# A change to a kernel

A Trainium2 kernel in raw Bass. Each change is traced through the code before it is run; then its result is given, and at the end why.

## The inputs

From the reference program:

~~~python
kernel_name = 'mk_lm_tower_d1_tok_ids1024_r4_835627'
~~~

The reference program's inputs, by name, type and shape:

~~~text
x: int32 [4, 512]
L0_tok_weight: float32 [256, 50257]
L0_tok_bias: float32 [256]
L0_attn_Wq: float32 [256, 128]
L0_attn_Wk: float32 [256, 128]
L0_attn_Wv: float32 [256, 256]
L0_attn_Wgk1: float32 [256, 16]
L0_attn_Wgk2: float32 [16, 128]
L0_attn_bgk2: float32 [128]
L0_attn_Wg: float32 [256, 256]
L0_attn_gnw: float32 [16]
L0_attn_Wo: float32 [256, 256]
L0_ffn_wq: float32 [256, 256]
L0_ffn_wk: float32 [256, 256]
L0_ffn_wv: float32 [256, 256]
L0_ffn_wo: float32 [256, 256]
L0_ffn_w_router: float32 [256, 8]
L0_ffn_wg: float32 [8, 256, 704]
L0_ffn_wu: float32 [8, 256, 704]
L0_ffn_wd: float32 [8, 704, 256]
L0_ffn_g1: float32 [256]
L0_ffn_g2: float32 [256]
~~~

## The kernel

This version passes the check below. Parts that the changes do not touch are left out, as marked.

~~~python
from contextlib import ExitStack
import numpy as np
import concourse.bass as bass
from concourse import mybir
ALU = mybir.AluOpType
ACT = mybir.ActivationFunctionType
AX = mybir.AxisListType
F32 = mybir.dt.float32
F16 = mybir.dt.float16
I32 = mybir.dt.int32
P = 128
B, T, D = 4, 512, 256
KC = D // P
TT = T // P
NT = B * TT
# ... lines 16 to 21 left out
UH, U = 8, B * H // 8
# ... lines 23 to 100 left out
class Order:
    def __init__(self, eng, sem):
        self.eng, self.sem, self.n = eng, sem, 0
    def after(self, ins):
        self.n += 1
        ins.then_inc(self.sem, 1)
        self.eng.wait_ge(self.sem, self.n)
def linear_attention(nc, ctx, s):
# ... lines 109 to 137 left out
    oT = lambda k: ps[:, 4 + k, :]
    v_of = lambda t: vz[:, t, :, 0:4:3, :]
    names = ["h", "mv", "rstd", "xn", "xTp", "xT", "z1p", "z1", "gkp", "qp", "kp", "vp", "v", "gp", "th", "sg",
             "zb", "lsig", "ls", "dout", "exps", "kst", "qx", "ksTp", "ksT", "ap", "att", "used", "sp", "sadd",
             "oT", "sq", "msp", "ln", "rinv", "og", "yp", "dve", "act", "pool"]
    sem = {n: ctx.enter_context(nc.semaphore("gla_" + n)) for n in names}
    block = ctx.enter_context(nc.Block())
    @block.gpsimd
    def _(eng):
        eng.wait_ge(s.const_in, 32)
        o = Order(eng, sem["pool"])
        for b in range(B):
# ... lines 150 to 160 left out
    def _(eng):
        eng.wait_ge(s.const_in, 32)
        o = Order(eng, sem["act"])
# ... lines 164 to 198 left out
        for b in range(B):
            decays(b)
            for k in range(KC):
                eng.wait_ge(sem["oT"], b + 1)
                if b:
                    eng.wait_ge(sem["yp"], b * 2)
                eng.activation(ogT[:, k, :], oT(k), ACT.Square).then_inc(sem["sq"], 1)
            if b + 1 < B:
# ... lines 207 to 209 left out
    def _(eng):
# ... lines 211 to 242 left out
        def chunks(b):
# ... lines 244 to 285 left out
            m.then_inc(sem["oT"], 1)
# ... lines 287 to 302 left out
        for b in range(B):
            chunks(b)
            eng.wait_ge(sem["att"], (b + 1) * TT * G)
            if b + 1 < B:
                transposes(b + 1)
            mean_squares(b)
            if b + 1 < B:
# ... lines 310 to 313 left out
    def _(eng):
        eng.wait_ge(s.const_in, 32)
        o = Order(eng, sem["dve"])
# ... lines 317 to 386 left out
        def chunks(b):
            for t in range(TT):
# ... lines 389 to 405 left out
                if b + 1 < B and t == 1:
                    moments(b + 1)
                if b + 1 < B and t == 2:
                    layernorm(b + 1)
        def normalise(b):
            for k in range(KC):
                eng.wait_ge(sem["rinv"], b * KC + k + 1)
                o.after(eng.scalar_tensor_tensor(ogT[:, k, :], oT(k), s.gnw_half, ogT[:, k, :], ALU.mult, ALU.mult))
# ... lines 414 to 423 left out
        for b in range(B):
# ... lines 425 to 429 left out
            if b + 1 < B:
                gate_bias(b + 1)
            normalise(b)
        add_outputs(B - 1)
def softmax_attention(nc, ctx, s):
# ... lines 435 to 438 left out
    oT = ar.take(KC, T)
    nT = oT
# ... lines 441 to 448 left out
    pT = ar.take(2, 10 * P)
    oq = ar.take(T)
    mx = ar.take(TT, UH)
    rden = ar.take(TT, 4)
    stats, mv, rn = ar.take(TT, 6), ar.take(B, TT, 2), ar.take(B, 2, TT)
    ssq, r2 = ar.take(TT), ar.take(TT)
    junk = ar.take(D)
    stage = ar.take(2, HID)
    ps, c = s.psum, s.const
    OUT, TAIL, MAXB, STK = 3, 4, 5, 7
    FILLS = []
    for t in range(TT):
        n = min(UH // 2, TT // (t + 1))
        FILLS.append([range(h + odd, h + 2 * n, 2) for h in range(0, UH, 2 * n) for odd in range(2)])
    BEFORE = [sum(len(f) for f in FILLS[:t]) for t in range(TT + 1)]
    filling = lambda u, t, k: u * BEFORE[TT] + BEFORE[t] + k
    half_of = lambda t, i: range(i * len(FILLS[t]) // 2, (i + 1) * len(FILLS[t]) // 2)
    at = {0: 0, 1: 4, 3: 7, 2: 8}
    names = ["mv", "rn", "n1", "n1Tp", "n1T", "pj", "va", "qkr", "rope", "hi", "stk", "sTp", "stT", "mp", "mx",
             "neg", "s2Tp", "q2T", "pp", "exp", "pv", "oq", "oqTp", "on", "oTp", "oT", "yp", "x", "g", "ssq",
             "r2", "n2", "nTp", "nT", "lp", "lg", "split", "w0", "w1", "dve", "act", "pool"]
    sem = {n: ctx.enter_context(nc.semaphore("att_" + n)) for n in names}
    block = ctx.enter_context(nc.Block())
    has_next = lambda u: u + 1 < U
    new_sequence = lambda u: u >= 0 and u % 2 == 0 and u // 2 + 1 < B
    closing = lambda u: u >= 2 and u % 2 == 0
    routing_turn = lambda u: u >= 3 and u % 2
    @block.gpsimd
    def _(eng):
        o = Order(eng, sem["pool"])
        def split(n):
            eng.wait_ge(sem[f"w{n % 2}"], 16 * (n // 2 + 1))
            w, w16 = stage[:, n % 2, :], (s.wg, s.wu)[n % 2]
            o.after(eng.tensor_scalar(w, w, W_SCALE, None, ALU.mult))
            o.after(eng.tensor_copy(w16[:, n // 2, 0, :], w))
            eng.tensor_tensor(w16[:, n // 2, 1, :], w, w16[:, n // 2, 0, :], ALU.subtract).then_inc(sem["split"], 1)
        def norm_factors(b):
            eng.wait_ge(sem["mv"], b + 1)
            eng.tensor_scalar(rn[:, b, 0, :], mv[:, b, :, 1], 1e-5, None, ALU.add).then_inc(sem["pool"], 1)
            eng.tensor_scalar(rn[:, b, 1, :], mv[:, b, :, 1], 1.0 + 1e-6, 1e-11, ALU.mult, ALU.add)\
               .then_inc(sem["pool"], 1)
            o.n += 2
            eng.wait_ge(sem["pool"], o.n)
            r = rn[:, b].rearrange("p a t -> p (a t)")
            eng.tensor_tensor(r, r, c("powers")[:, 0:2 * TT], ALU.pow).then_inc(sem["rn"], 1)
        def rms_factors(b):
            eng.wait_ge(sem["ssq"], (b + 1) * TT)
            o.after(eng.tensor_scalar(r2, ssq, 1.0 / D, 1e-6, ALU.mult, ALU.add))
            eng.tensor_tensor(r2, r2, c("powers")[:, 0:TT], ALU.pow).then_inc(sem["r2"], 1)
        chunks = iter(range(2 * X * KC))
        def splits(n):
            for _ in range(n):
                split(next(chunks))
        norm_factors(0)
        for u in range(-1, U):
            splits(1 if u in (-1, U - 1) else 2)
            if new_sequence(u):
                norm_factors(u // 2 + 1)
            splits(1 if u in (-1, U - 1) else 2)
            if closing(u):
                rms_factors(u // 2 - 1)
        rms_factors(B - 1)
    @block.sync
    def _(eng):
        def store_tokens(b):
            eng.wait_ge(sem["n2"], (b + 1) * TT)
            eng.dma_start(s.tokens[b * TT * P:(b + 1) * TT * P, :].rearrange("(t p) d -> p t d", p=P),
                          s.n2[:, b * TT:(b + 1) * TT, :]).then_inc(s.tokens_out, 16)
        for n in range(2 * X * KC):
            if n >= 2:
                eng.wait_ge(sem["split"], n - 1)
            eng.dma_start(stage[:, n % 2, :], s.wgu_dram[n % 2][n // 2]).then_inc(sem[f"w{n % 2}"], 16)
            if n in (18, 26):
                store_tokens((n - 18) // 8)
        store_tokens(2)
        for b in range(3):
            eng.wait_ge(s.tokens_out, 16 * (b + 1))
            eng.wait_ge(sem["nTp"], (b + 1) * KC)
            for n in (2 * b, 2 * b + 1):
                s.load_down(eng, n)
# ... lines 529 to 535 stand in the diff
        def v_and_high(u, t):
            n = u * TT + t
            eng.wait_ge(sem["qkr"], n + 1)
            if u >= 2:
                eng.wait_ge(sem["pv"], (u - 1) * UH)
            hv = lambda a: a.rearrange("p (h d) -> p h d", d=HD)
            eng.activation(vh[:, u % 2, t, :, 0:HD], hv(ps[:, MAXB + t % 2, 2 * UH * HD:3 * UH * HD]), ACT.Copy)\
               .then_inc(sem["va"], 1)
            eng.wait_ge(sem["rope"], n + 1)
            if u:
                eng.wait_ge(sem["s2Tp"], u * 2)
            two = lambda a: a.rearrange("p h (j d) -> p h j d", d=HD)
            q, k = hv(qk[:, t % 2, 0:UH * HD]), hv(qk[:, t % 2, UH * HD:2 * UH * HD])
            eng.activation(two(sq[:, t, :, 0:2 * HD]), spread(q, 2, 2), ACT.Copy, scale=HD ** -0.5)\
               .then_inc(sem["hi"], 1)
            eng.activation(two(sk[:, t, :, 0:3 * HD])[:, :, 0:3:2, :], spread(k, 2, 2), ACT.Copy)\
               .then_inc(sem["hi"], 1)
        def stacks_out(u, t):
            eng.wait_ge(sem["sTp"], u * TT + t + 1)
            both = ps[:, STK, :].bitcast(F16).rearrange("p (s a n) -> p s a n", s=2, n=P)
            for i, dst in enumerate((qT, kT)):
                eng.activation(dst[:, u % 2, :, t * P:(t + 1) * P], both[:, i], ACT.Copy).then_inc(sem["stT"], 1)
        def shifted_q_out(u, ts):
            for t in ts:
                eng.wait_ge(sem["s2Tp"], u * 2 + t // 2 + 1)
                two = ps[:, (TAIL, STK)[t // 2], :].bitcast(F16).rearrange("p (s a n) -> p s a n", s=2, n=P)
                eng.activation(qT[:, u % 2, :, t * P:(t + 1) * P], two[:, t % 2], ACT.Copy).then_inc(sem["q2T"], 1)
        def exponentials(u, h):
            n = u * UH + h
            eng.wait_ge(sem["pp"], n + 1)
            if n >= 2:
                eng.wait_ge(sem["pv"], n - 1)
            src = ps[:, 0:3, :].rearrange("p a n -> p (a n)")[:, 0:10 * P]
            eng.activation(pT[:, n % 2, :], src, ACT.Exp).then_inc(sem["exp"], 1)
        def quad_out(quad):
            eng.wait_ge(sem["pv"], 4 * (quad + 1))
            if quad:
                eng.wait_ge(sem["oqTp"], quad)
            eng.activation(oq, ps[:, OUT, :], ACT.Copy).then_inc(sem["oq"], 1)
        def tail_out(name, b, k):
            eng.wait_ge(sem[name + "p"], b * KC + k + 1)
            if name == "oT" and b:
                eng.wait_ge(sem["lp"], b)
            if name == "nT":
                eng.wait_ge(sem["yp"], (b + 1) * 2)
            eng.activation(oT[:, k, :], ps[:, TAIL, :], ACT.Copy).then_inc(sem[name], 1)
        def squares(b):
            eng.wait_ge(sem["g"], (b + 1) * 2)
            for t in range(TT):
                eng.activation(junk, x[:, t, :], ACT.Square, accum_out=ssq[:, t:t + 1]).then_inc(sem["ssq"], 1)
                eng.wait_ge(sem["ssq"], b * TT + t + 1)
        def turn(u):
            def step(h):
                if u >= 0:
                    exponentials(u, h)
            step(0)
            if u >= 1:
                quad_out(2 * u - 1)
            step(1)
            if has_next(u):
                v_and_high(u + 1, 0)
                v_and_high(u + 1, 1)
            step(2)
            if has_next(u):
                stacks_out(u + 1, 0)
            if closing(u):
                tail_out("oT", u // 2 - 1, 0)
            step(3)
            if has_next(u):
                stacks_out(u + 1, 1)
            if closing(u):
                tail_out("oT", u // 2 - 1, 1)
            if routing_turn(u):
                tail_out("nT", (u - 3) // 2, 0)
            step(4)
            if u >= 0:
                quad_out(2 * u)
            if routing_turn(u):
                tail_out("nT", (u - 3) // 2, 1)
            if has_next(u):
                v_and_high(u + 1, 2)
                v_and_high(u + 1, 3)
            step(5)
            if has_next(u):
                stacks_out(u + 1, 2)
            step(6)
            if has_next(u):
                stacks_out(u + 1, 3)
            step(7)
            if new_sequence(u):
                n1_out(u // 2 + 1, 0)
            if closing(u):
                squares(u // 2 - 1)
            if new_sequence(u):
# ... lines 630 to 642 stand in the diff
    @block.tensor
    def _(eng):
        eng.wait_ge(s.att_w_in, s.att_w_n - 1)
        def n1_up(b, k):
            eng.wait_ge(sem["n1"], (b + 1) * TT)
            if k:
                eng.wait_ge(sem["n1T"], b * KC + k)
            elif b:
                eng.wait_ge(sem["stT"], 2 * (2 * b) * TT)
            for t in range(TT):
                m = eng.transpose(ps[:, STK, t * P:(t + 1) * P], s.n2[:, b * TT + t, k * P:(k + 1) * P], c("ident"))
            m.then_inc(sem["n1Tp"], 1)
        def project(u, t):
            n = u * TT + t
            if t == 0:
                eng.wait_ge(sem["n1T"], (u // 2 + 1) * KC)
                if u:
                    eng.wait_ge(sem["mx"], filling(u, 0, 0))
            if t >= 2:
                eng.wait_ge(sem["va"], n - 1)
            w = s.wqkv.rearrange("p k (j g n) -> p k j g n", j=3, g=2)
            for k in range(KC):
                m = eng.matmul(ps[:, MAXB + t % 2, 0:3 * UH * HD], n1T[:, k, t * P:(t + 1) * P],
                               w[:, k, :, u % 2, :], start=k == 0, stop=k == KC - 1)
            m.then_inc(sem["pj"], 1)
        def stack_up(u, t):
            n = u * TT + t
            eng.wait_ge(sem["stk"], n + 1)
            if t:
                eng.wait_ge(sem["stT"], 2 * n)
            for i, stack in enumerate((sq, sk)):
                for a in range(UH // 2):
                    at_word = (i * UH // 2 + a) * P // 2
                    m = eng.transpose(ps[:, STK, at_word:at_word + P // 2].bitcast(F16),
                                      stack[:, t, 2 * a:2 * a + 2, :].rearrange("p h d -> p (h d)"), s.ident16)
            m.then_inc(sem["sTp"], 1)
        def max_scores(u, t, ks):
            eng.wait_ge(sem["stT"], 2 * (u * TT + t + 1))
            for k in ks:
                n, width = filling(u, t, k), (t + 1) * P
                if t == 0 and k < 2:
                    eng.wait_ge(sem["va"], (u + 1) * TT)
                else:
                    eng.wait_ge(sem["mx"], n - 1)
                for i, h in enumerate(FILLS[t][k]):
                    rows, out = slice(h % 2 * ST, (h % 2 + 1) * ST), ps[:, MAXB + k % 2, i * width:(i + 1) * width]
                    eng.matmul(out, qT[rows, u % 2, h // 2, t * P:(t + 1) * P], kT[rows, u % 2, h // 2, 0:width],
                               start=True, stop=True, skip_group_check=True)
                    m = eng.matmul(out[:, t * P:], s.ident16, s.future_k, start=False, stop=True,
                                   skip_group_check=True)
                m.then_inc(sem["mp"], 1)
        def shifted_q(u, ts):
            for t in ts:
                eng.wait_ge(sem["neg"], u * TT + t + 1)
                if t == 0:
                    eng.wait_ge(sem["stT"], 2 * (u + 1) * TT)
                    eng.wait_ge(sem["n1T"], min((u + 1) // 2 + 1, B) * KC)
                for a in range(UH // 2):
                    at_word = (t % 2 * UH // 2 + a) * P // 2
                    m = eng.transpose(ps[:, (TAIL, STK)[t // 2], at_word:at_word + P // 2].bitcast(F16),
                                      sq[:, t, 2 * a:2 * a + 2, :].rearrange("p h d -> p (h d)"), s.ident16)
                if t % 2:
                    m.then_inc(sem["s2Tp"], 1)
        def scores(u, h):
            n = u * UH + h
            rows = slice((h % 2) * ST, (h % 2 + 1) * ST)
            if n:
                eng.wait_ge(sem["exp"], n)
            spot = lambda kt, w: ps[:, at[kt] // 4, at[kt] % 4 * P:(at[kt] % 4 + w) * P]
            for kt in range(TT):
                eng.matmul(spot(kt, TT - kt), kT[rows, u % 2, h // 2, kt * P:(kt + 1) * P],
                           qT[rows, u % 2, h // 2, kt * P:T], start=kt != 3, stop=True, skip_group_check=True)
            for kt in range(TT):
                m = eng.matmul(spot(kt, 1), s.ident16, s.future_q, start=False, stop=True, skip_group_check=True)
            m.then_inc(sem["pp"], 1)
        def weighted_values(u, h):
            n, j = u * UH + h, h % 4
            eng.wait_ge(sem["exp"], n + 1)
            if j == 0 and n:
                eng.wait_ge(sem["oq"], n // 4)
            for kt in range(TT):
                m = eng.matmul(ps[32 * j:32 * j + 32, OUT, kt * P:T],
                               va[:, u % 2, kt, h * (HD + 1):h * (HD + 1) + 32],
                               pT[:, n % 2, at[kt] * P:(at[kt] + TT - kt) * P],
                               start=kt == 0, stop=True, skip_group_check=True)
            m.then_inc(sem["pv"], 1)
        def queries_back(quad):
            eng.wait_ge(sem["oq"], quad + 1)
            if quad:
                eng.wait_ge(sem["on"], quad)
            for t in range(TT):
# ... lines 734 to 740 stand in the diff
                m = eng.transpose(ps[:, TAIL, t * P:(t + 1) * P], heads[:, t, k * P:(k + 1) * P], c("ident"))
            m.then_inc(sem["oTp"], 1)
        def output_projection(b, i):
            eng.wait_ge(sem["oT"], (b + 1) * KC)
            for t in (2 * i, 2 * i + 1):
                for k in range(KC):
                    m = eng.matmul(ps[:, TAIL, (t % 2) * D:(t % 2 + 1) * D], oT[:, k, t * P:(t + 1) * P],
                                   s.wo[:, k, :], start=k == 0, stop=k == KC - 1)
            m.then_inc(sem["yp"], 1)
        def n2_up(b, k):
            eng.wait_ge(sem["n2"], (b + 1) * TT)
            if k:
                eng.wait_ge(sem["nT"], b * KC + k)
            for t in range(TT):
                m = eng.transpose(ps[:, TAIL, t * P:(t + 1) * P], s.n2[:, b * TT + t, k * P:(k + 1) * P], c("ident"))
            m.then_inc(sem["nTp"], 1)
        def router(b):
            eng.wait_ge(sem["nT"], (b + 1) * KC)
            for t in range(TT):
                for k in range(KC):
                    m = eng.matmul(ps[:, TAIL, t * X:(t + 1) * X], nT[:, k, t * P:(t + 1) * P], s.wr[:, k, :],
                                   start=k == 0, stop=k == KC - 1)
            m.then_inc(sem["lp"], 1)
        def turn(u):
            last = (u - 3) // 2
            def step(h):
                if u >= 0:
                    if h < UH - 1:
                        scores(u, h + 1)
                    weighted_values(u, h)
            if has_next(u):
                project(u + 1, 0)
            if u >= 0:
                eng.wait_ge(sem["q2T"], (u + 1) * TT)
                scores(u, 0)
            if has_next(u):
                project(u + 1, 1)
            step(0)
            if u >= 1:
# ... lines 780 to 785 stand in the diff
                project(u + 1, 2)
                project(u + 1, 3)
            step(2)
            if closing(u):
                heads_up(u // 2 - 1, 1)
            if routing_turn(u):
                eng.wait_ge(sem["on"], 2 * u)
                n2_up(last, 0)
            if has_next(u):
                stack_up(u + 1, 1)
            step(3)
            if closing(u):
                output_projection(u // 2 - 1, 0)
            if routing_turn(u):
                n2_up(last, 1)
            if has_next(u):
                max_scores(u + 1, 0, half_of(0, 0))
            step(4)
            if has_next(u):
                max_scores(u + 1, 0, half_of(0, 1))
            if u >= 0:
                if closing(u):
                    eng.wait_ge(sem["g"], (u // 2 - 1) * 2 + 1)
                if routing_turn(u):
                    eng.wait_ge(sem["nT"], (last + 1) * KC)
                queries_back(2 * u)
            if has_next(u):
                stack_up(u + 1, 2)
                max_scores(u + 1, 1, half_of(1, 0))
            step(5)
            if has_next(u):
                max_scores(u + 1, 1, half_of(1, 1))
            if closing(u):
                eng.wait_ge(sem["on"], 2 * u + 1)
                output_projection(u // 2 - 1, 1)
            if routing_turn(u):
                eng.wait_ge(sem["on"], 2 * u + 1)
                router(last)
            if has_next(u):
                stack_up(u + 1, 3)
                max_scores(u + 1, 2, half_of(2, 0))
            step(6)
            if new_sequence(u):
                n1_up(u // 2 + 1, 0)
            if has_next(u):
                max_scores(u + 1, 2, half_of(2, 1))
            step(7)
            if has_next(u):
                max_scores(u + 1, 3, half_of(3, 0))
            if new_sequence(u):
                n1_up(u // 2 + 1, 1)
            if has_next(u):
                if u >= 0:
                    eng.wait_ge(sem["on"], 2 * u + 1)
                if closing(u):
                    eng.wait_ge(sem["g"], (u // 2) * 2)
                if routing_turn(u):
                    eng.wait_ge(sem["lg"], last + 1)
# ... lines 844 to 858 stand in the diff
            output_projection(B - 1, i)
        eng.wait_ge(sem["g"], B * 2)
        for k in range(KC):
            n2_up(B - 1, k)
        router(B - 1)
    @block.vector
    def _(eng):
        eng.wait_ge(s.att_w_in, s.att_w_n - 1)
        o = Order(eng, sem["dve"])
        v3 = lambda a: a.rearrange("p (h d) -> p h d", d=HD)
        half = HD // 2
        def moments(b):
            for t in range(TT):
                eng.bn_stats(stats[:, t, :], s.h[:, b * TT + t, :]).then_inc(sem["dve"], 1)
            o.n += TT
            eng.wait_ge(sem["dve"], o.n)
            for t in range(TT):
                m = eng.bn_aggr(mv[:, b, t, :], stats[:, t, :])
                if t < TT - 1:
                    m.then_inc(sem["dve"], 1)
            o.n += TT - 1
            m.then_inc(sem["mv"], 1)
            eng.wait_ge(sem["mv"], b + 1)
            eng.wait_ge(sem["dve"], o.n)
        def normalised(b, factor, out, done):
            for t in range(TT):
                eng.tensor_scalar(out[:, t, :], s.h[:, b * TT + t, :], mv[:, b, t, 0:1], rn[:, b, factor, t:t + 1],
                                  ALU.subtract, ALU.mult).then_inc(sem[done], 1)
        def rmsnormed(b):
            eng.wait_ge(sem["rn"], b + 1)
            normalised(b, 1, s.n2[:, b * TT:(b + 1) * TT, :], "n1")
        def rotate(u, t):
            n = u * TT + t
            eng.wait_ge(sem["pj"], n + 1)
            if n >= 2:
                eng.wait_ge(sem["hi"], 2 * (n - 1))
            qkp = v3(ps[:, MAXB + t % 2, 0:2 * UH * HD])
            cos, sin = (c(name)[:, t * HD:(t + 1) * HD] for name in ("cos", "sin"))
            o.after(eng.tensor_tensor(v3(qk[:, t % 2]), qkp, spread(cos, 1, 2 * UH), ALU.mult))
            o.after(eng.tensor_tensor(v3(rot)[:, :, 0:half], qkp[:, :, half:HD], spread(sin[:, 0:half], 1, 2 * UH),
                                      ALU.mult))
            eng.tensor_tensor(v3(rot)[:, :, half:HD], qkp[:, :, 0:half], spread(sin[:, half:HD], 1, 2 * UH),
                              ALU.mult).then_inc(sem["qkr"], 1)
            eng.wait_ge(sem["qkr"], n + 1)
            eng.tensor_tensor(qk[:, t % 2], qk[:, t % 2], rot, ALU.add).then_inc(sem["rope"], 1)
            eng.wait_ge(sem["rope"], n + 1)
        def low_halves(u, t):
            n = u * TT + t
            eng.wait_ge(sem["hi"], 2 * n + 2)
            o.after(eng.memset(sq[:, t, :, 3 * HD:3 * HD + 1], 0.0))
            o.after(eng.scalar_tensor_tensor(sq[:, t, :, 2 * HD:3 * HD], v3(qk[:, t % 2, 0:UH * HD]), HD ** -0.5,
                                             sq[:, t, :, 0:HD], ALU.mult, ALU.subtract))
            eng.tensor_tensor(sk[:, t, :, HD:2 * HD], v3(qk[:, t % 2, UH * HD:2 * UH * HD]), sk[:, t, :, 0:HD],
                              ALU.subtract).then_inc(sem["stk"], 1)
            eng.wait_ge(sem["stk"], n + 1)
        def maxima(u, t, ks):
            for k in ks:
                n, hs = filling(u, t, k), FILLS[t][k]
                eng.wait_ge(sem["mp"], n + 1)
                of_heads = ps[:, MAXB + k % 2, 0:len(hs) * (t + 1) * P].rearrange("p (h n) -> p h n", h=len(hs))
                eng.tensor_reduce(mx[:, t, hs.start:hs.stop:2], of_heads, AX.X, ALU.max).then_inc(sem["mx"], 1)
            if ks.stop == len(FILLS[t]):
                eng.wait_ge(sem["mx"], n + 1)
                eng.wait_ge(sem["sTp"], u * TT + t + 1)
                eng.tensor_scalar(sq[:, t, :, 3 * HD:3 * HD + 1], mx[:, t, :].unsqueeze(2), -1.0, None, ALU.mult)\
                   .then_inc(sem["neg"], 1)
                eng.wait_ge(sem["neg"], u * TT + t + 1)
        def divided(quad):
            eng.wait_ge(sem["oqTp"], quad + 1)
            out = ps[:, TAIL, :].rearrange("p (t h d) -> p t h d", t=TT, h=4)
            o.after(eng.reciprocal(rden.unsqueeze(3), out[:, :, :, HD:HD + 1]))
            if quad >= 4:
                eng.wait_ge(sem["oTp"], quad // 4 * KC)
            q = quad % 4
            hq = heads[:, :, q * 4 * HD:(q + 1) * 4 * HD].rearrange("p t (h d) -> p t h d", h=4)
            eng.tensor_tensor(hq, out[:, :, :, 0:HD], spread(rden, 3, HD), ALU.mult).then_inc(sem["on"], 1)
            eng.wait_ge(sem["on"], quad + 1)
        def layernormed(b):
            eng.wait_ge(sem["ssq"], b * TT)
            normalised(b, 0, x, "x")
        def add_attention(b, i):
            eng.wait_ge(sem["yp"], b * 2 + i + 1)
            eng.wait_ge(sem["x"], (b + 1) * TT)
            x2 = x[:, 2 * i:2 * i + 2, :]
            eng.tensor_tensor(x2, x2, ps[:, TAIL, :].rearrange("p (t d) -> p t d", t=2), ALU.add)\
               .then_inc(sem["g"], 1)
            eng.wait_ge(sem["g"], b * 2 + i + 1)
        def n2_and_h(b):
            hb = s.h[:, b * TT:(b + 1) * TT, :]
            o.after(eng.tensor_tensor(hb, hb, x, ALU.add))
            eng.wait_ge(sem["r2"], b + 1)
            for t in range(TT):
                eng.scalar_tensor_tensor(s.n2[:, b * TT + t, :], x[:, t, :], r2[:, t:t + 1], s.g2,
                                         ALU.mult, ALU.mult).then_inc(sem["n2"], 1)
            eng.wait_ge(sem["n2"], (b + 1) * TT)
        def logits(b):
            eng.wait_ge(sem["lp"], b + 1)
            eng.tensor_copy(s.logits[:, b * TT:(b + 1) * TT, :],
                            ps[:, TAIL, 0:TT * X].rearrange("p (t x) -> p t x", t=TT)).then_inc(sem["lg"], 1)
        def turn(u):
            if has_next(u):
                rotate(u + 1, 0)
                rotate(u + 1, 1)
            if u >= 1:
                divided(2 * u - 1)
            if has_next(u):
                low_halves(u + 1, 0)
                low_halves(u + 1, 1)
            if routing_turn(u):
                n2_and_h((u - 3) // 2)
            if new_sequence(u):
                moments(u // 2 + 1)
            if has_next(u):
                rotate(u + 1, 2)
                rotate(u + 1, 3)
            if closing(u):
                layernormed(u // 2 - 1)
            if closing(u):
                add_attention(u // 2 - 1, 0)
            if has_next(u):
                maxima(u + 1, 0, half_of(0, 0))
                low_halves(u + 1, 2)
                low_halves(u + 1, 3)
                maxima(u + 1, 0, half_of(0, 1))
            if new_sequence(u):
                rmsnormed(u // 2 + 1)
            if has_next(u):
                maxima(u + 1, 1, half_of(1, 0))
            if u >= 0:
                divided(2 * u)
            if has_next(u):
                maxima(u + 1, 1, half_of(1, 1))
                maxima(u + 1, 2, half_of(2, 0))
            if closing(u):
                add_attention(u // 2 - 1, 1)
            if has_next(u):
                maxima(u + 1, 2, half_of(2, 1))
                maxima(u + 1, 3, half_of(3, 0))
            if routing_turn(u):
# ... lines 998 to 1003 stand in the diff
            m = eng.tensor_scalar(s.wqkv[:, k, :], s.wqkv[:, k, :], s.g1[:, k:k + 1], None, ALU.mult)
            if k < KC - 1:
                o.after(m)
        m.then_inc(s.att_w_in, 1)
        o.after(eng.memset(sq[:, :, :, 3 * HD:ST], 0.0))
        o.after(eng.memset(sk[:, :, :, 3 * HD:ST], 0.0))
        o.after(eng.memset(sk[:, :, :, 3 * HD:3 * HD + 1], 1.0))
        for u in range(2):
            o.after(eng.memset(va[:, u, :, UH * (HD + 1):VW], 0.0))
            o.after(eng.memset(vh[:, u, :, :, HD:HD + 1], 1.0))
# ... lines 1014 to 1020 stand in the diff
        logits(B - 1)
def routing(nc, ctx, s):
    ar = Arena(s.scratch, s.scratch_words)
    ar.at = s.wd_words
    tx = lambda: ar.take(NT, X)
    eq, one1, one2, lg2, both, pref, tot = (tx() for _ in range(7))
    m1, m2, pick, w1s, w2s = (ar.take(NT) for _ in range(5))
    incl, excl, tot_e = ar.take(X, NT), ar.take(X, NT), ar.take(X, NT)
    n_t, end_t = ar.take(X), ar.take(X)
    free = Arena(s.wqkv[:, :, :].rearrange("p k n -> p (k n)"), KC * 3 * D)
    slot, col, row = ar.take(TOP, NT), ar.take(TOP, NT), ar.take(TOP, NT)
    slot_i, col_i = (ar.take(TOP * NT).bitcast(I32).rearrange("p (i t) -> p i t", i=TOP) for _ in range(2))
    in_row = ar.take(TOP * NT, P, dtype=F16)
    in_tile = free.take(TOP * NT, XT, dtype=F16)
    cmp_t, own = free.take(XT, X), free.take(XT)
    token1, second, spare = (free.take(XT) for _ in range(3))
    tiles_i = ar.tensor[:, ar.at:ar.at + X].bitcast(I32)
    ps, c = s.psum, s.const
    names = ["both", "cnt", "in", "src", "e", "we", "dve", "pad", "scaled", "hi", "lo_dve", "lo_pool"]
    sem = {n: ctx.enter_context(nc.semaphore("route_" + n)) for n in names}
    block = ctx.enter_context(nc.Block())
    @block.vector
    def _(eng):
        o = Order(eng, sem["dve"])
        eng.wait_ge(s.tokens_out, 16 * 3)
        for n in range(DQ - 1, STAGES, DQ):
            eng.memset(s.stage[HC[-1][1]:P, n, DC - 1, :], 0.0).then_inc(sem["pad"], 1)
        thirds = iter(range(DQ - 1, X * DQ, DQ))
        def low_parts(k):
            for _ in range(k):
                n = next(thirds)
                eng.wait_ge(sem["hi"], n + 1)
                eng.scalar_tensor_tensor(s.wd[:, n * DC:(n + 1) * DC, 1, :], s.stage[:, n % STAGES], W_SCALE,
                                         s.wd[:, n * DC:(n + 1) * DC, 0, :], ALU.mult, ALU.subtract)\
                   .then_inc(sem["lo_dve"], 1)
        def first_of_the_largest(values, top, onehot):
            o.after(eng.tensor_reduce(top, values, AX.X, ALU.max))
            o.after(eng.tensor_tensor(eq, values, spread(top, 2, X), ALU.is_equal))
            o.after(eng.tensor_tensor(eq, eq, spread(c("rank8"), 1, NT), ALU.mult))
            o.after(eng.tensor_reduce(pick, eq, AX.X, ALU.max))
            o.after(eng.tensor_tensor(onehot, eq, spread(pick, 2, X), ALU.is_equal))
        lg = s.logits[:, :, :]
        first_of_the_largest(lg, m1, one1)
        o.after(eng.scalar_tensor_tensor(lg2, one1, -3e38, lg, ALU.mult, ALU.add))
        first_of_the_largest(lg2, m2, one2)
        eng.tensor_tensor(both, one1, one2, ALU.add).then_inc(sem["both"], 1)
        eng.tensor_tensor(w2s, m2, m1, ALU.subtract).then_inc(sem["e"], 1)
        low_parts(2)
        eng.wait_ge(sem["we"], 1)
        o.after(eng.tensor_scalar(w1s, w2s, 1.0, None, ALU.add))
        o.after(eng.reciprocal(s.w[:, 0, :], w1s))
        o.after(eng.tensor_tensor(s.w[:, 1, :], w2s, s.w[:, 0, :], ALU.mult))
        eng.wait_ge(sem["cnt"], 1)
        o.after(eng.tensor_copy(pref, ps[:, 0, 0:NT * X].rearrange("p (t e) -> p t e", e=X)))
        o.after(eng.tensor_copy(tot_e, ps[:, 1, 0:NT * X].rearrange("p (t e) -> p e t", e=X)))
        o.after(eng.tensor_tensor_scan(incl.rearrange("p e t -> p (e t)"), c("ereset"),
                                       tot_e.rearrange("p e t -> p (e t)"), 0.0, ALU.mult, ALU.add))
        o.after(eng.tensor_tensor(excl, incl, tot_e, ALU.subtract))
        o.after(eng.tensor_scalar(tiles_i, incl[:, :, NT - 1], P - 1.0, None, ALU.add))
        o.after(eng.tensor_scalar(tiles_i, tiles_i, 7, None, ALU.arith_shift_right))
        o.after(eng.tensor_copy(n_t, tiles_i))
        low_parts(1)
        o.after(eng.tensor_tensor_scan(end_t, c("ones")[:, 0:X], n_t, 0.0, ALU.mult, ALU.add))
        o.after(eng.tensor_tensor(cmp_t, spread(end_t, 1, XT), spread(c("count")[:, 0:XT], 2, X), ALU.is_le))
        o.after(eng.tensor_reduce(own, cmp_t, AX.X, ALU.add))
        o.after(eng.tensor_scalar(s.expert[:, :], own, X - 1.0, None, ALU.min))
        o.after(eng.tensor_tensor(n_t, end_t, n_t, ALU.subtract))
        o.after(eng.tensor_scalar(n_t, n_t, float(P), None, ALU.mult))
        o.after(eng.tensor_tensor(excl, excl, spread(n_t, 2, NT), ALU.add))
        o.after(eng.tensor_tensor(pref, pref, excl.rearrange("p e t -> p t e"), ALU.add))
        low_parts(1)
        for i, onehot in enumerate((one1, one2)):
            o.after(eng.tensor_tensor(lg2, onehot, pref, ALU.mult))
            o.after(eng.tensor_reduce(slot[:, i, :], lg2, AX.X, ALU.add))
        o.after(eng.tensor_copy(slot_i, slot))
        o.after(eng.tensor_scalar(col_i, slot_i, 7, None, ALU.arith_shift_right))
        o.after(eng.tensor_copy(col, col_i))
        o.after(eng.scalar_tensor_tensor(row, col, -float(P), slot, ALU.mult, ALU.add))
        flat = lambda a: a.rearrange("p i t -> p (i t)")
        o.after(eng.tensor_tensor(in_tile, spread(c("count")[:, 0:XT], 1, TOP * NT), spread(flat(col), 2, XT),
# ... lines 1101 to 1146 left out
        eng.wait_ge(sem["both"], 1)
# ... lines 1148 to 1165 left out
def experts(nc, ctx, s):
# ... lines 1167 to 1178 left out
    sem = {n: ctx.enter_context(nc.semaphore("exp_" + n)) for n in names}
    block = ctx.enter_context(nc.Block())
    def turns(tile, eng):
# ... lines 1182 to 1187 left out
        for j in range(2 * pairs + 3, XT):
            tile(j, j % 2, (j + 1) // 2 + 1, last=j == XT - 1)
    @block.gpsimd
    def _(eng):
        eng.wait_ge(s.tokens_out, 16 * B)
# ... lines 1193 to 1210 left out
    def _(eng):
# ... lines 1212 to 1230 left out
        def tile(j, r, nth, first=False, last=False):
# ... lines 1232 to 1247 left out
            if not last:
# ... lines 1249 to 1255 left out
            if last:
# ... lines 1257 to 1262 left out
    def _(eng):
# ... lines 1264 to 1267 left out
        def tile(j, r, nth, first=False, last=False):
# ... lines 1269 to 1274 left out
            if not last:
# ... lines 1276 to 1283 left out
    def _(eng):
# ... lines 1285 to 1293 left out
        def tile(j, r, nth, first=False, last=False):
# ... lines 1295 to 1301 left out
            if not last:
# ... lines 1303 to 1310 left out
            if last:
                result(j, r, j // 2)
        turns(tile, eng)
def combine(nc, ctx, s, out):
# ... lines 1315 to 1317 left out
    back = [ctx.enter_context(nc.semaphore(f"comb_back{b}")) for b in range(B)]
# ... lines 1319 to 1331 left out
    def _(eng):
        for b in range(B):
# ... lines 1334 to 1342 left out
def build(nc, a, out):
    s = Shared()
    with ExitStack() as ctx:
        sb = lambda name, shape, dt=F32: ctx.enter_context(nc.sbuf_tensor(name, shape, dt))
        sem = lambda name: ctx.enter_context(nc.semaphore(name))
        s.psum = ctx.enter_context(nc.psum_tensor("psum", [P, 8, 512], F32))
# ... lines 1349 to 1392 left out
        s.rows_in = [sem(f"rows_in{b}") for b in range(B)]
# ... lines 1394 to 1451 left out
def kernel(**inputs):
# ... lines 1453 to 1478 left out
    return r.results[0]["out_y"].reshape(B, T, D)
~~~

## The check

Each version is built for the chip and then run in the instruction-level simulator with its race detector on. The run must end, and the outputs must be finite and agree with the reference within bounds. A version can fail by a data race, a semaphore race, a deadlock, NaN or inf, wrong values, a read of memory that it has not written, or a refusal by the build. The simulator fills memory that was never written with NaN and refuses most reads of bytes that still belong to an earlier tile.

## Change 1, to the kernel above

~~~diff
--- before.py
+++ after.py
@@ -529,7 +529,6 @@
         store_tokens(3)
     @block.scalar
     def _(eng):
-        o = Order(eng, sem["act"])
         def n1_out(b, k):
             eng.wait_ge(sem["n1Tp"], b * KC + k + 1)
             eng.activation(n1T[:, k, :], ps[:, STK, :], ACT.Copy).then_inc(sem["n1T"], 1)
@@ -630,13 +629,14 @@
                 n1_out(u // 2 + 1, 1)
             if has_next(u):
                 shifted_q_out(u + 1, range(TT))
+            else:
+                tail_out("oT", B - 1, 0)
         for k in range(KC):
             n1_out(0, k)
         for u in range(-1, U):
             turn(u)
         quad_out(2 * U - 1)
-        for k in range(KC):
-            tail_out("oT", B - 1, k)
+        tail_out("oT", B - 1, 1)
         squares(B - 1)
         for k in range(KC):
             tail_out("nT", B - 1, k)
@@ -734,7 +734,7 @@
                 m = eng.transpose(ps[:, TAIL, t * P:(t + 1) * P], oq[:, t * P:(t + 1) * P], c("ident"))
             m.then_inc(sem["oqTp"], 1)
         def heads_up(b, k):
-            eng.wait_ge(sem["on"], 4 * (b + 1))
+            eng.wait_ge(sem["on"], 4 * b + 2 * (k + 1))
             if k:
                 eng.wait_ge(sem["oT"], b * KC + k)
             for t in range(TT):
@@ -780,6 +780,7 @@
                 queries_back(2 * u - 1)
             step(1)
             if closing(u):
+                eng.wait_ge(sem["on"], 2 * u)
                 heads_up(u // 2 - 1, 0)
             if has_next(u):
                 stack_up(u + 1, 0)
@@ -844,15 +845,17 @@
                 shifted_q(u + 1, (0, 1))
                 max_scores(u + 1, 3, half_of(3, 1))
                 shifted_q(u + 1, (2, 3))
+            else:
+                eng.wait_ge(sem["lg"], last + 1)
+                heads_up(B - 1, 0)
         for k in range(KC):
             n1_up(0, k)
         eng.wait_ge(s.att_w_in, s.att_w_n)
         for u in range(-1, U):
             turn(u)
-        eng.wait_ge(sem["lg"], B - 1)
+        eng.wait_ge(sem["oT"], (B - 1) * KC + 1)
         queries_back(2 * U - 1)
-        for k in range(KC):
-            heads_up(B - 1, k)
+        heads_up(B - 1, 1)
         for i in range(2):
             if i:
                 eng.wait_ge(sem["g"], (B - 1) * 2 + 1)
@@ -998,6 +1001,8 @@
                 logits((u - 3) // 2)
             if has_next(u):
                 maxima(u + 1, 3, half_of(3, 1))
+            else:
+                layernormed(B - 1)
         moments(0)
         rmsnormed(0)
         for k in range(KC):
@@ -1014,7 +1019,6 @@
         for u in range(-1, U):
             turn(u)
         divided(2 * U - 1)
-        layernormed(B - 1)
         for i in range(2):
             add_attention(B - 1, i)
         n2_and_h(B - 1)
~~~

### Trace

1. Hunks in order.
- ScalarE: `o = Order(eng, sem["act"])` is removed (semaphore `act`).
- ScalarE turn end: without a next unit, `tail_out("oT", B - 1, 0)` runs there (TAIL bank 4, `oT[:,0]`, semaphore `oT`). The closing loop becomes the single k=1 call.
- `heads_up`: the wait on `on` becomes `4 * b + 2 * (k + 1)`.
- PE closing turns: a wait `on >= 2 * u` is added before `heads_up(.., 0)`.
- PE turn end: an else branch with a wait on `lg` and `heads_up(B - 1, 0)`. After the loop, the `lg` wait becomes `oT >= (B - 1) * KC + 1`, and only `heads_up(B - 1, 1)` remains.
- DVE: `layernormed(B - 1)` moves from after `divided(2 * U - 1)` to the end of the last turn (`x`, semaphore `x`).

2. Ranges. B=4, KC=2 and TT=4. `heads` has D=256 columns, and `divided` writes 4·HD columns per quad with `q = quad % 4`, so four quads per sequence fill 256 columns when HD=16. The printed `quad // 4 * KC` agrees. H is on a left-out line, but `closing(u)` serving `u // 2 - 1` implies two units per sequence, so U=8. Closing turns are 2, 4, 6; routing turns are 3, 5, 7; only u=7 lacks a next unit.

3. Is the removed `o` used in the ScalarE block? The diff shows `n1_out` and the tail, and the rest of the block is printed. Every instruction increments a named semaphore with `.then_inc`, and no `o.after` or `o.n` occurs. The remaining `act` entry is a semaphore nobody waits on. Nothing depends on the line.

4. Does the weaker wait cover the data that is read? `heads_up(b, k)` reads columns k·128 to k·128+127. Quad q writes q·64 to q·64+63, so k=0 needs quads 4b and 4b+1, which is `on >= 4b+2`; k=1 needs all four, `on >= 4b+4`. For b=3 these are 14 and 16. `divided` increments `on` on the instruction that writes `hq`, once per quad, in order. The data is covered.

5. The old wait also protected TAIL in closing turns. At u=2, `queries_back(3)` writes TAIL, `divided(3)` reads it and brings `on` to 4. The new `eng.wait_ge(sem["on"], 2 * u)` asks for 4 before `heads_up(0, 0)`; at u=4 it asks for 8, at u=6 for 12. These equal the old `4 * (b + 1)`. The k=1 value is also 4b+4. Closing turns keep their ordering.

6. Can the early `heads_up(3, 0)` overwrite TAIL while someone still reads it? PE order in turn 7 is `queries_back(13)`, `n2_up(2, 0)`, `n2_up(2, 1)`, `queries_back(14)`, `router(2)`, then the else branch.
- The reader of quad 14 is `divided(14)`. Before `router(last)` PE waits `on >= 2 * u + 1` = 15.
- The ScalarE copies for `nT` are awaited by `nT >= (last + 1) * KC` before `queries_back(14)`.
- The router's reader is `logits(2)`, which sets `lg` to 3; the else branch waits `last + 1` = 2 + 1 = 3.

So every DVE and ScalarE access to bank 4 is finished, and no cross-engine bank collision remains. `last` is assigned at the head of PE's `turn`, so the name exists there.

7. ScalarE's new call: `tail_out("oT", 3, 0)` waits `oTp >= 7`. `oTp` stands at 6 after three sequences, and `heads_up(3, 0)` makes it 7. It writes `oT[:,0]`, which is also `nT[:,0]`, read by `router(2)`. The line `if name == "oT" and b: eng.wait_ge(sem["lp"], b)` asks for `lp >= 3`, which is attached to the last matmul of `router(2)`. Matmuls complete in program order, so the reads are over. `oT` becomes 7.

8. The tail on PE: the wait `oT >= 3*2+1` = 7 precedes `queries_back(15)`, which overwrites TAIL. The ScalarE copy that read k=0 has therefore completed. The dropped wait on `lg >= 3` is already taken earlier on the same queue. `queries_back(15)` then waits `oq >= 16` and `on >= 15`, and sets `oqTp` to 16. `divided(15)` reads TAIL and sets `on` to 16. `heads_up(3, 1)` waits `on >= 16` and `oT >= 7`, writes TAIL, and sets `oTp` to 8. ScalarE copies and sets `oT` to 8, which `output_projection(3, 0)` awaits before writing TAIL. The chain has no gap.

9. `divided(15)` writes `heads` columns 192–255 and waits `oTp >= 15 // 4 * 2` = 6. Could `heads_up(3, 0)` still be reading? It reads columns 0–127, so there is no overlap; `divided(14)` writes 128–191, also disjoint.

10. Does the new position deadlock? ScalarE stops at `oTp >= 7` before issuing `quad_out(15)`. PE must get through turn 7 without `quad_out(15)`: its last `weighted_values(7, 7)` needs `exp >= 64`, given by `step(7)` before the stop. The fifth head, n=60, needs `oq >= 15`, given by `quad_out(14)` earlier. The else branch needs `lg >= 3` from DVE's `logits(2)`, which waits only on `lp >= 3`; the earlier `divided(14)` waits on `oqTp >= 15` and `oTp >= 6`, both reachable. After the stop, ScalarE issues `quad_out(15)` with `pv >= 64` and `oqTp >= 15` satisfied. PE's wait for `oT >= 7` needs only the copy. No cycle forms.

11. `layernormed(3)` now precedes `divided(15)`. It waits `ssq >= 12`; `squares(2)` ran in ScalarE's turn 6, so this is reachable and ends ScalarE's reads of `x`. The other readers of `x` are DVE's own: `add_attention(2, i)` in turn 6, each followed by its wait on `g`, and `n2_and_h(2)`, earlier in turn 7: its `h` update goes through `o.after`, and its `n2` writes are followed by `n2 >= 12`. The inputs are `s.h` rows of sequence 3, not changed by `n2_and_h(2)`, plus `mv[3]` and `rn[3]`; the `rn >= 4` wait was taken in `rmsnormed(3)`. `x` goes from 12 to 16, and `add_attention(3, i)` waits `x >= 16` before reading. GpSimd does not touch `x`.

12. Could a count be met by another increment? `oT` is incremented only by ScalarE's `tail_out` of that name, `oTp` only by `heads_up`, `lg` only by `logits`, each in one queue and ascending. `nT` has its own semaphore despite the shared buffer. The final `tail_out("nT", 3, 0)` still waits `yp >= 8`, so output projections have finished reading `oT`.

13. Operands are of the old kinds: fp32 PE transposes into one bank, and ScalarE PSUM copies into SBUF. No space changes.

14. Weighing: no fault was found. The riskiest new access is `heads_up(3, 0)` writing TAIL inside turn 7. It is closed by `eng.wait_ge(sem["lg"], last + 1)` together with the `on >= 15` wait before `router`, and its copy is protected by `oT >= 7` before `queries_back(15)`. The version is expected to pass.

Verdict before the run: it passes the check (chance of passing: 95 in 100).

### Result

The version passed the check.

## Why change 1 passed

A near version failed with a data race:

~~~text
PsumBankConflict: PSUM bank conflict (core 0): DVE READ(psum) and the earlier PE WRITE(psum) both use PSUM bank 4, partitions 0-31, and nothing orders them: the earlier instruction is PE instruction #1207 and engine DVE is only synchronized with PE instructions through #1192.
Prior Instruction I-3550 :  PE Matmult out=[dt.float32@psum_set+2304:[[4096, 128], [1, 128]]] in=[dt.float32@const_set:[[968, 128], [1, 128]], dt.float32@scratch_set+1536:[[17536, 128], [1, 128]]] start_tensor_calc=True stop_tensor_calc=True is_transpose=True tile_size=(128, 128) tile_position=(0, 0) 
[cut]
~~~

From that version to this one:

~~~diff
--- before.py
+++ after.py
@@ -781,4 +781,5 @@
             step(1)
             if closing(u):
+                eng.wait_ge(sem["on"], 2 * u)
                 heads_up(u // 2 - 1, 0)
             if has_next(u):
~~~

The easiest break is PSUM bank 4 (TAIL) in closing turns. The `heads_up` wait had two jobs: `on >= 4 * (b + 1)` said that the quads were in `heads`, and that DVE had finished reading TAIL. The new `4 * b + 2 * (k + 1)` keeps only the first for k=0.

At u=2, `queries_back(3)` fills TAIL and `divided(3)` reads it. `heads_up(0, 0)` would need only `on >= 2`, met before that read. The added `eng.wait_ge(sem["on"], 2 * u)` asks for 4, which `divided(3)` gives after its read of `out`. At u=4 and u=6 it asks for 8 and 12, the old values.

The near version differs by that line alone. Its message names a DVE read and a PE transpose write in bank 4, with DVE synchronized only through PE #1192 and the write at #1207. The likely pair is a `divided` read of an odd quad and the k=0 `heads_up` transpose; the message names neither function. The PSUM page supplies the rule: different engines on one bank and quadrant need ordering, whatever the address.

In the last turn no closing branch runs; `eng.wait_ge(sem["lg"], last + 1)`, the wait `on >= 15` before `router`, and `oT >= 7` before `queries_back(15)` guard the bank.

On a chip. No chip run of this version is shown, and a pass in the simulator leaves that open.

The trace in hindsight. Step 5 decided it: it saw that the old wait also protected TAIL, and recounted 4, 8 and 12 for the added wait. The near run supports exactly that. Steps 6 to 8 close the other new use of the bank, the early `heads_up(3, 0)`: `on >= 15`, `nT >= 6`, `lg >= 3`, `lp >= 3` and `oT >= 7` all recount. Step 10's order of `quad_out(14)`, head n=60 and `exp >= 64` holds, and the pass settles its deadlock question for the simulator. Step 2 inferred H from `closing`, since its line is left out; B=4 and `quad // 4 * KC` agree with it.

To carry over. When a semaphore wait before a write into a shared PSUM bank is lowered because less data is needed, check whether the old value also held back the write until the bank's previous reader finished, at every call site.
